# A change to a kernel

A Trainium2 kernel in Tile. Each change is traced through the code before it is run; then its result is given, and at the end why.

## The inputs

From the reference program:

~~~python
kernel_name = 'mk_adaln_attn_ffn_d1_seqx_r4_c9ca4f'
~~~

The reference program's inputs, by name, type and shape:

~~~text
x: float32 [4, 512, 512]
fside_BxSxS_0: float32 [4, 512, 512]
cond_512: float32 [4, 128]
L0_cond_w: float32 [512]
L0_cond_u: float32 [512]
L0_attn_ln1_g: float32 [512]
L0_attn_ln1_b: float32 [512]
L0_attn_ln2_g: float32 [512]
L0_attn_ln2_b: float32 [512]
L0_attn_tm_w: float32 [512]
L0_attn_tm_u: float32 [512]
L0_attn_tm_mu_r: float32 [512]
L0_attn_tm_mu_k: float32 [512]
L0_attn_tm_mu_v: float32 [512]
L0_attn_tm_Wr: float32 [512, 512]
L0_attn_tm_Wk: float32 [512, 512]
L0_attn_tm_Wv: float32 [512, 512]
L0_attn_tm_Wout: float32 [512, 512]
L0_attn_cm_mu_r: float32 [512]
L0_attn_cm_mu_k: float32 [512]
L0_attn_cm_Wr: float32 [512, 512]
L0_attn_cm_Wk: float32 [512, 512]
L0_attn_cm_Wv: float32 [512, 512]
L0_cond2_w: float32 [512]
L0_cond2_u: float32 [512]
L0_ffn_gate_w: float32 [32, 512]
L0_ffn_gate_bias: float32 [32]
L0_ffn_fc1_w: float32 [256, 512]
L0_ffn_fc2_w: float32 [512, 256]
L0_ffn_w1: float32 [32, 256, 256]
L0_ffn_w2: float32 [32, 256, 256]
L0_ffn_shared_up_w: float32 [1024, 512]
L0_ffn_shared_down_w: float32 [512, 1024]
~~~

## The kernel

This version passes the check below.

~~~python
import math
from contextlib import ExitStack
import concourse.bass as bass
import concourse.tile as tile
from concourse import mybir
from concourse._compat import with_exitstack
from concourse.masks import make_identity, make_upper_triangular
F32 = mybir.dt.float32
AF = mybir.ActivationFunctionType
ALU = mybir.AluOpType
AX = mybir.AxisListType
P = 128
B = 4
T = 512
C = 512
NC = C // P
E = 32
G = 4
EG = E // G
NT = T // P
BIG = 3.0e38
K = 8
NI = B * NT
ROWS = B * T
REGION = ROWS + P
PAIRS = 80
MIXED = 16
WIDTH = 256 + E + 1
SUMS = 4
EXP30 = math.exp(30.0)
UNIT = NC * T
VECS = [
    "L0_cond_w", "L0_cond_u", "L0_cond2_w", "L0_cond2_u",
    "L0_attn_ln1_g", "L0_attn_ln1_b", "L0_attn_ln2_g", "L0_attn_ln2_b", "L0_attn_tm_u",
    "L0_attn_tm_mu_r", "L0_attn_tm_mu_k", "L0_attn_tm_mu_v", "L0_attn_cm_mu_r", "L0_attn_cm_mu_k",
]
@with_exitstack
def model_kernel(ctx: ExitStack, tc: tile.TileContext, a: dict, out: bass.AP):
    nc = tc.nc
    const = ctx.enter_context(tc.tile_pool(name="const", bufs=1))
    keep = ctx.enter_context(tc.tile_pool(name="keep", bufs=1))
    dram = ctx.enter_context(tc.tile_pool(name="dram", bufs=1, space=bass.MemoryType.DRAM))
    big = keep.tile([P, 16 * UNIT], F32, tag="big", name="big")
    def views(first, n, count):
        o = first * UNIT
        return [big[:, o + i * n : o + (i + 1) * n] for i in range(count)]
    class Ring:
        def __init__(self, all_views):
            self.all, self.i = all_views, -1
        def __call__(self):
            self.i += 1
            return self.all[self.i % len(self.all)]
    def chunked(v, n=NC):
        return v.rearrange("p (c t) -> p c t", c=n)
    done = [None]
    def product(dst, lhs, rhs, n):
        for k in range(n):
            done[0] = nc.tensor.matmul(dst, lhsT=lhs(k), rhs=rhs(k), start=(k == 0), stop=(k == n - 1))
    ab = ctx.enter_context(ExitStack())
    psum = ab.enter_context(tc.tile_pool(name="psum", bufs=4, space=bass.MemoryType.PSUM))
    cpool = ab.enter_context(tc.tile_pool(name="cpool", bufs=1))
    bp = ab.enter_context(tc.tile_pool(name="bpool", bufs=1))
    def acc_tile():
        return psum.tile([P, 2, T], F32, tag="ps", name="ps")
    used = 0
    def ring(n, count, chunks=None):
        nonlocal used
        vs = [big[:, used + i * n : used + (i + 1) * n] for i in range(count)]
        used += n * count
        return Ring([chunked(v, chunks) for v in vs] if chunks else vs)
    y_ring = ring(UNIT, 3, NC)
    w_ring = ring(UNIT, 3, NC)
    m_ring = ring(UNIT, 3, NC)
    d_ring = ring(UNIT, 2, NC)
    g_ring = ring(UNIT, 1, NC)
    r_ring = ring(2 * T, 2, 2)
    h_ring = ring(UNIT, 1, NC)
    z_ring = ring(UNIT, 1, NC)
    z_ring.all.append(cpool.tile([P, NC, T], F32, tag="z", name="z"))
    step_rings = {"fnum": ring(T, 2), "euv": ring(T, 1)}
    assert used <= 16 * UNIT
    lat_ring = Ring([cpool.tile([P, NT, WIDTH], F32, tag=f"lat{i}", name="lat") for i in range(2)])
    side = cpool.tile([P, 10 * T], F32, tag="side", name="side")
    at = 0
    for tag, n, count in (("ekx", 2 * T, 2), ("k", T, 2), ("fden", T, 2), ("eu", T, 1), ("inv", T, 1)):
        step_rings[tag] = Ring([side[:, at + i * n : at + (i + 1) * n] for i in range(count)])
        at += n * count
    step_rings["k"].all += ring(T, 1).all
    assert used <= 16 * UNIT
    zero = z_ring.all[0].rearrange("p c t -> p (c t)")
    z_again = {0: y_ring.all[1], 1: y_ring.all[2], 2: y_ring.all[1]}
    sh_own = bp.tile([P, NC, T], F32, tag="sh", name="sh")
    shs = [[sh_own, chunked(views(13, UNIT, 1)[0])], [sh_own, chunked(side[:, :UNIT])]]
    halves_at = [views(9, 2 * T, 4), views(9, 2 * T, 1) + [side[:, UNIT + i * 2 * T : UNIT + (i + 1) * 2 * T] for i in range(3)]]
    bases = [[[chunked(v, 2) for v in vs[:2]], [chunked(v, 2) for v in vs[2:]]] for vs in halves_at]
    ET = mybir.EngineType
    written = ctx.enter_context(ExitStack())
    written.enter_context(tc.manual_schedule(engines={ET.PE, ET.SP, ET.DVE, ET.Activation}))
    first_k = step_rings["k"]()
    nc.sync.dma_start(first_k, a["side"][0, 0])
    vec = const.tile([P, len(VECS) * NC], F32, tag="vec", name="vec")
    nc.sync.dma_start(vec, a["vecs"])
    temb = const.tile([B, P], F32, tag="temb", name="temb")
    nc.sync.dma_start(temb, a["cond"])
    first_y = y_ring()
    for h in range(2):
        nc.sync.dma_start(
            first_y[:, 2 * h : 2 * h + 2, :], a["x"][0, 2 * h : 2 * h + 2].rearrange("c p t -> p c t")
        )
    ones = const.tile([P, P], F32, tag="ones", name="ones")
    nc.vector.memset(ones, 1.0)
    ident = const.tile([P, P], F32, tag="ident", name="ident")
    make_identity(nc, ident)
    def exps():
        nc.scalar.preload_act_table_set("natural_log_exp_and_others")
    exps()
    def col(name, c):
        i = VECS.index(name) * NC + c
        return vec[:, i : i + 1]
    def cols(name):
        i = VECS.index(name) * NC
        return vec[:, i : i + NC]
    ews = {}
    for cond in ("L0_cond", "L0_cond2"):
        ew = ews[cond] = const.tile([P, NC], F32, tag=cond + "ew", name="ew")
        nc.scalar.activation(ew, cols(cond + "_w"), AF.Exp)
        nc.scalar.activation(ew, ew, AF.Exp, scale=-1.0)
    tm_ub = const.tile([P, NC], F32, tag="tm_ub", name="tm_ub")
    nc.gpsimd.tensor_scalar(tm_ub, cols("L0_attn_tm_u"), math.log(1e8), None, ALU.add)
    own_g, prior_g, own_b = {}, {}, {}
    for which, mus in (("ln1", ("tm_mu_k", "tm_mu_v", "tm_mu_r")), ("ln2", ("cm_mu_k", "cm_mu_r"))):
        for mu in mus:
            own_g[mu] = const.tile([P, NC], F32, tag=mu + "g", name="own_g")
            prior_g[mu] = const.tile([P, NC], F32, tag=mu + "p", name="prior_g")
            own_b[mu] = const.tile([P, NC], F32, tag=mu + "b", name="own_b")
            m, g, b = (cols("L0_attn_" + n) for n in (mu, which + "_g", which + "_b"))
            nc.gpsimd.tensor_tensor(own_g[mu], m, g, ALU.mult)
            nc.gpsimd.tensor_tensor(own_b[mu], m, b, ALU.mult)
            nc.gpsimd.tensor_scalar(prior_g[mu], m, -1.0, 1.0, ALU.mult, ALU.add)
            nc.gpsimd.tensor_tensor(prior_g[mu], prior_g[mu], g, ALU.mult)
    def time_factor():
        tsum = const.tile([B, 1], F32, tag="tsum", name="tsum")
        nc.vector.tensor_reduce(tsum, temb, axis=AX.X, op=ALU.add)
        diagonal = const.tile([B, B], F32, tag="diagonal", name="diagonal")
        nc.vector.tensor_scalar(diagonal, ident[:B, :B], tsum, None, ALU.mult)
        ps = acc_tile()
        nc.tensor.matmul(ps[:, 0, :B], lhsT=ones[:B, :], rhs=diagonal, start=True, stop=True)
        tf = const.tile([P, B], F32, tag="tf", name="tf")
        nc.scalar.activation(tf, ps[:, 0, :B], AF.Sigmoid)
        tf_decay = const.tile([P, B], F32, tag="tf_decay", name="tf_decay")
        nc.vector.tensor_scalar(tf_decay, tf, 0.5, 0.5, ALU.mult, ALU.add)
        for cond, ew in ews.items():
            dec = decays[cond] = const.tile([P, B, NC], F32, tag=cond + "decay", name="decay")
            nc.vector.tensor_tensor(
                dec, ew.unsqueeze(1).to_broadcast([P, B, NC]), tf_decay.unsqueeze(2).to_broadcast([P, B, NC]), ALU.mult
            )
            rests[cond] = const.tile([P, B, NC], F32, tag=cond + "rest", name="rest")
            less = const.tile([P, B, NC], F32, tag=cond + "less", name="less")
            nc.vector.tensor_scalar(less, dec, -1.0, 1.0, ALU.mult, ALU.add)
            nc.vector.scalar_tensor_tensor(rests[cond], dec, 1.0, less, ALU.add, ALU.mult)
        nc.vector.tensor_scalar(tf_neg, tf, -0.2, -0.8, ALU.mult, ALU.add)
    decays, rests = {}, {}
    tf_neg = const.tile([P, B], F32, tag="tf_neg", name="tf_neg")
    eps = const.tile([P, 1], F32, tag="eps", name="eps")
    nc.vector.memset(eps, 1e-5)
    mean_w = const.tile([P, P], F32, tag="mean_w", name="mean_w")
    nc.vector.memset(mean_w, 1.0 / C)
    tiny = const.tile([P, 1], F32, tag="tiny", name="tiny")
    nc.vector.memset(tiny, 1e-30)
    before = const.tile([P, P], F32, tag="before", name="before")
    make_upper_triangular(nc, before, 1.0, diag=False)
    upto = const.tile([E, E], F32, tag="upto", name="upto")
    make_upper_triangular(nc, upto, 1.0, diag=True)
    lower = const.tile([P, G, G], F32, tag="lower", name="lower")
    nc.vector.memset(lower, 0.0)
    for g in range(1, G):
        nc.vector.memset(lower[:, g, 0:g], 1.0)
    def numbers(tag, p, n, step, base=0, pool=const):
        t = pool.tile([p, n], F32, tag=tag, name=tag)
        nc.gpsimd.iota(t, [[step, n]], base=base, channel_multiplier=0, allow_small_or_imprecise_dtypes=True)
        return t
    region = numbers("region", P, E, REGION, 1)
    token = const.tile([P, NI], F32, tag="token", name="token")
    nc.gpsimd.iota(token, [[P, NI]], base=0, channel_multiplier=1, allow_small_or_imprecise_dtypes=True)
    seen = const.tile([P, E], F32, tag="seen", name="seen")
    nc.vector.memset(seen, 0.0)
    x_dram = dram.tile([E * REGION + 3 * P, WIDTH], F32, tag="x_dram", name="x_dram")
    sum_dram = [dram.tile([ROWS + P, 256], F32, tag=f"sum{i}", name=f"sum{i}") for i in range(SUMS)]
    z_dram = [dram.tile([NC, P, T], F32, tag=f"z{b}", name=f"z{b}") for b in range(B)]
    base_dram = [dram.tile([NC, P, T], F32, tag=f"base{b}", name=f"base{b}") for b in range(B)]
    ekx_dram = [dram.tile([NC, P, 2, T], F32, tag=f"ekx{b}", name=f"ekx{b}") for b in range(B)]
    def wkv(b, cond, dst, first):
        summed = first and b == 0
        def tmp(tag):
            return step_rings[tag]()
        def load(c):
            if first and b == c == 0:
                return first_k
            k = tmp("k")
            nc.sync.dma_start(k, a["side"][b, c])
            if first:
                return k
            ekx = tmp("ekx").rearrange("p (i t) -> p i t", i=2)
            nc.sync.dma_start(ekx, ekx_dram[b][c])
            return k, ekx
        def chunk(c):
            if first:
                return ahead.pop(0), tmp("ekx").rearrange("p (i t) -> p i t", i=2)
            return ahead.pop(0)
        def exp_k(k, ekx):
            if first:
                nc.scalar.activation(ekx[:, 1, :], k, AF.Exp)
        def exp_u(c, k):
            eu = tmp("eu")
            nc.scalar.activation(eu, k, AF.Exp, bias=col(cond + "_u", c))
            return eu
        def finish():
            c, den, num, inv = behind.pop()
            nc.vector.tensor_tensor(den, den, inv, ALU.mult)
            nc.vector.scalar_tensor_tensor(num, inv, 1e8, num, ALU.min, ALU.mult)
            nc.vector.scalar_tensor_tensor(dst[:, c, :], den, -2.0, num, ALU.add, ALU.mult)
        depth = 2 if first else 1
        ahead, behind = [load(c) for c in range(depth)], []
        yield
        k, ekx = chunk(0)
        exp_k(k, ekx)
        eu = exp_u(0, k)
        if summed:
            time_factor()
        nc.scalar.activation(dst, dst, AF.Sigmoid)
        exps()
        yield
        for c in range(NC):
            decb = decays[cond][:, b, c : c + 1].to_broadcast([P, T])
            if c + depth < NC:
                ahead.append(load(c + depth))
            ek, ekv = ekx[:, 0, :], ekx[:, 1, :]
            if first:
                nc.vector.tensor_scalar(ek, ekv, EXP30, None, ALU.min)
                nc.vector.scalar_tensor_tensor(ekv, ekv, EXP30, k, ALU.min, ALU.mult)
                nc.sync.dma_start(ekx_dram[b][c], ekx)
            den, num = tmp("fden"), tmp("fnum")
            for f, data in ((den, ek), (num, ekv)):
                nc.vector.tensor_tensor_scan(f, decb, data, 0.0, ALU.mult, ALU.add)
                nc.scalar.activation(
                    f[:, : T - 1], f[:, : T - 1], AF.Identity, scale=rests[cond][:, b, c : c + 1]
                )
            euv = tmp("euv")
            nc.vector.scalar_tensor_tensor(euv, eu, EXP30, k, ALU.min, ALU.mult)
            if behind:
                finish()
            if c + 1 < NC:
                next_k, next_ekx = chunk(c + 1)
                exp_k(next_k, next_ekx)
            yield
            for f in (den, num):
                nc.vector.tensor_tensor_scan(f[:, ::-1], decb, f[:, ::-1], 0.0, ALU.mult, ALU.add)
            nc.vector.scalar_tensor_tensor(den, eu, EXP30, den, ALU.min, ALU.add)
            inv = tmp("inv")
            nc.scalar.activation(inv, den, AF.Ln, bias=tiny)
            nc.scalar.activation(inv, inv, AF.Exp, scale=-1.0)
            if summed:
                ps = acc_tile()[:, 0, :]
                nc.tensor.matmul(ps, lhsT=ident, rhs=euv, start=True, stop=False)
                nc.tensor.matmul(ps, lhsT=ident, rhs=num, start=False, stop=True)
            else:
                ps = num
                nc.vector.tensor_tensor(num, num, euv, ALU.add)
            nc.vector.scalar_tensor_tensor(num, ps, tf_neg[:, b : b + 1], dst[:, c, :], ALU.mult, ALU.mult)
            behind.append((c, den, num, inv))
            if c + 1 < NC:
                k, ekx = next_k, next_ekx
                eu = exp_u(c + 1, k)
            yield
        finish()
        yield
    ys, zs = {}, {}
    def first_wkv(b):
        y = ys[b] = y_ring() if b else first_y
        if b:
            nc.sync.dma_start(y, a["x"][b].rearrange("c p t -> p c t"))
        yield from wkv(b, "L0_cond", y, True)
    def second_wkv(b):
        z = zs[b] = z_ring()
        nc.gpsimd.dma_start(z, base_dram[b][:, :, :].rearrange("c p t -> p c t"))
        yield from wkv(b, "L0_cond2", z, False)
        if b + 1 < B:
            nc.gpsimd.dma_start(z_dram[b][:, :, :].rearrange("c p t -> p c t"), z)
        yield
    halves = [slice(0, NC // 2), slice(NC // 2, NC)]
    def over(v):
        return v.unsqueeze(1).to_broadcast([P, NC // 2, T])
    def layernorm(src, which, *mus, lone=False):
        sq = h_ring()
        def add_up(dst, v):
            nc.vector.tensor_tensor(dst, v[:, halves[0], :], v[:, halves[1], :], ALU.add)
            nc.vector.tensor_tensor(dst[:, 0, :], dst[:, 0, :], dst[:, 1, :], ALU.add)
        def mean(i, v, n):
            product(ps[:, i, :], lambda k: mean_w, lambda k: v[:, k, :], n)
        if not lone:
            add_up(sq[:, halves[0], :], src)
            yield
        ps = acc_tile()
        mean(0, *((src, NC) if lone else (sq, 1)))
        yield
        xc = d_ring()
        for s in halves:
            nc.vector.tensor_tensor(xc[:, s, :], src[:, s, :], over(ps[:, 0, :]), ALU.subtract)
            nc.scalar.activation(sq[:, s, :], xc[:, s, :], AF.Square)
        if not lone:
            yield
            add_up(sq[:, halves[0], :], sq)
        mean(1, sq, NC if lone else 1)
        yield
        rstd = cpool.tile([P, T], F32, tag="rstd", name="rstd")
        nc.scalar.activation(rstd, ps[:, 1, :], AF.Ln, bias=eps)
        nc.scalar.activation(rstd, rstd, AF.Exp, scale=-0.5)
        step = sq[:, 0, :]
        nc.vector.scalar_tensor_tensor(step, ps[:, 1, :], eps, rstd, ALU.add, ALU.mult)
        nc.vector.scalar_tensor_tensor(step, step, -0.5, rstd, ALU.mult, ALU.mult)
        nc.vector.scalar_tensor_tensor(rstd, step, 1.5, rstd, ALU.add, ALU.mult)
        for s in halves:
            nc.vector.tensor_tensor(xc[:, s, :], xc[:, s, :], over(rstd), ALU.mult)
        yield
        ms = []
        for mu in mus:
            m = m_ring()
            nc.scalar.copy(m[:, :, 0], own_b[mu])
            for c in range(NC):
                nc.scalar.activation(
                    m[:, c, 1:], xc[:, c, : T - 1], AF.Identity,
                    bias=col(f"L0_attn_{which}_b", c), scale=prior_g[mu][:, c : c + 1],
                )
                nc.vector.scalar_tensor_tensor(
                    m[:, c, :], xc[:, c, :], own_g[mu][:, c : c + 1], m[:, c, :], ALU.mult, ALU.add
                )
            ms.append(m)
            yield
        return ms
    tm = ["tm_Wk", "tm_Wv", "tm_Wr", "tm_Wout"]
    cm = ["cm_Wr", "cm_Wk", "cm_Wv"]
    both = tm[:3] + cm[:1] + tm[3:] + cm[1:]
    coming = iter(tm + both + both + both + cm)
    here = []
    def load_weights():
        name = next(coming, None)
        if name:
            here.append((name, w_ring()))
            nc.sync.dma_start(here[-1][1], a[name])
    def dense(name, m):
        while len(here) < 3:
            n = len(here)
            load_weights()
            if len(here) == n:
                break
        loaded, w = here.pop(0)
        assert loaded == name
        got = []
        for s in halves:
            ps = acc_tile()
            for k in range(NC):
                for i in range(2):
                    f = s.start + i
                    done[0] = nc.tensor.matmul(
                        ps[:, i, :], lhsT=w[:, k, f * P : (f + 1) * P], rhs=m[:, k, :],
                        start=(k == 0), stop=(k == NC - 1),
                    )
            got.append((s, ps))
            yield
        return got
    def time_mix(b):
        y = ys[b]
        mk, mv, mr = yield from layernorm(y, "ln1", "tm_mu_k", "tm_mu_v", "tm_mu_r", lone=b < 2)
        g = g_ring()
        for s, ps in (yield from dense("tm_Wk", mk)):
            for i in range(2):
                c = s.start + i
                nc.scalar.activation(g[:, c, :], ps[:, i, :], AF.Sigmoid, bias=tm_ub[:, c : c + 1])
        exps()
        yield
        for s, ps in (yield from dense("tm_Wv", mv)):
            nc.vector.tensor_tensor(g[:, s, :], g[:, s, :], ps, ALU.mult)
        yield
        for s, ps in (yield from dense("tm_Wr", mr)):
            r = r_ring()
            nc.scalar.activation(r, ps, AF.Sigmoid)
            nc.vector.tensor_tensor(g[:, s, :], g[:, s, :], r, ALU.mult)
        exps()
        yield
        for s, ps in (yield from dense("tm_Wout", g)):
            nc.vector.tensor_tensor(y[:, s, :], y[:, s, :], ps, ALU.add)
        yield
        add_to_base(b, y)
        yield
    def add_to_base(b, v):
        nc.gpsimd.dma_start(base_dram[b][:, :, :].rearrange("c p t -> p c t"), v, accum_op=ALU.add)
    def channel_mix(b):
        mr, mk = yield from layernorm(ys[b], "ln2", "cm_mu_r", "cm_mu_k")
        gate = d_ring()
        for s, ps in (yield from dense("cm_Wr", mr)):
            nc.scalar.activation(gate[:, s, :], ps, AF.Sigmoid)
        exps()
        yield
        k2 = g_ring()
        for s, ps in (yield from dense("cm_Wk", mk)):
            nc.scalar.activation(k2[:, s, :], ps, AF.Relu)
            nc.scalar.activation(k2[:, s, :], k2[:, s, :], AF.Square)
        yield
        for s, ps in (yield from dense("cm_Wv", k2)):
            nc.vector.tensor_tensor(gate[:, s, :], gate[:, s, :], ps, ALU.mult)
        yield
        add_to_base(b, gate)
        yield
    fg = bp.tile([P, NC, 256 + E], F32, tag="fg", name="fg")
    gate_b = const.tile([P, E], F32, tag="gate_b", name="gate_b")
    def load_router():
        nc.sync.dma_start(fg[:, :, :256], a["fc1"])
        nc.sync.dma_start(fg[:, :, 256:], a["gate_w"])
        nc.sync.dma_start(gate_b, a["gate_b"].to_broadcast([P, E]))
    def small(tag, shape, dtype=F32, bufs=1):
        return bp.tile([P, *shape], dtype, tag=tag, name=tag, bufs=bufs)
    def route(b):
        z = zs[b]
        score = small("score", [NT, E])
        lats = lat_ring()
        for t in range(0, NT, 2):
            ps = acc_tile()
            for i in range(2):
                o = (t + i) * P
                product(ps[:, i, : 256 + E], lambda k: z[:, k, o : o + P], lambda k: fg[:, k, :], NC)
            nc.scalar.activation(score[:, t : t + 2, :], ps[:, :, 256 : 256 + E], AF.Sigmoid)
            if t and b == 0:
                exps()
            nc.scalar.copy(lats[:, t : t + 2, :256], ps[:, :, :256])
        sb = small("sb", [NT * G, EG])
        nc.vector.tensor_tensor(
            sb.rearrange("p (t g) e -> p t (g e)", t=NT), score,
            gate_b.unsqueeze(1).to_broadcast([P, NT, E]), ALU.add,
        )
        top = small("top", [NT * G, EG])
        for i in range(NT * G):
            nc.vector.max(out=top[:, i, :], in_=sb[:, i, :])
        gs = small("gs", [NT, G])
        nc.vector.tensor_tensor(
            gs.rearrange("p t g -> p (t g)"), top[:, :, 0], top[:, :, 1], ALU.add
        )
        other = gs.unsqueeze(2).to_broadcast([P, NT, G, G])
        own = gs.unsqueeze(3).to_broadcast([P, NT, G, G])
        ahead = small("ahead", [NT, G, G])
        equal = small("equal", [NT, G, G])
        nc.vector.tensor_tensor(ahead, other, own, ALU.is_gt)
        nc.vector.tensor_tensor(equal, other, own, ALU.is_equal)
        nc.vector.tensor_tensor(
            equal, equal, lower.unsqueeze(1).to_broadcast([P, NT, G, G]), ALU.mult
        )
        nc.vector.tensor_tensor(ahead, ahead, equal, ALU.add)
        rank = small("rank", [NT * G])
        nc.vector.tensor_reduce(
            rank, ahead.rearrange("p t g j -> p (t g) j"), axis=AX.X, op=ALU.add
        )
        on = small("on", [NT * G])
        nc.vector.tensor_scalar(on, rank, 2.0, None, ALU.is_lt)
        off = small("off", [NT * G])
        nc.vector.tensor_scalar(off, on, -1.0, BIG, ALU.add, ALU.mult)
        nc.vector.tensor_tensor(sb, sb, on.unsqueeze(2).to_broadcast([P, NT * G, EG]), ALU.mult)
        nc.vector.tensor_tensor(sb, sb, off.unsqueeze(2).to_broadcast([P, NT * G, EG]), ALU.add)
        sbt = sb.rearrange("p (t g) e -> p t (g e)", t=NT)
        top8 = small("top8", [NT, 8])
        left = small("left", [NT, E])
        for t in range(NT):
            nc.vector.max(out=top8[:, t, :], in_=sbt[:, t, :])
            nc.vector.match_replace(
                out=left[:, t, :], in_to_replace=top8[:, t, :], in_values=sbt[:, t, :],
                imm_value=-1.1 * BIG,
            )
        mask = small("mask", [NT, E])
        nc.vector.tensor_tensor(mask, left, sbt, ALU.not_equal)
        prior = small("prior", [NT, E])
        for t in range(NT):
            last = seen if t == 0 else prior[:, t - 1, :]
            nc.vector.tensor_copy(prior[:, t, :], seen) if t == 0 else nc.vector.tensor_tensor(
                prior[:, t, :], last, mask[:, t - 1, :], ALU.add
            )
        nc.vector.tensor_tensor(seen, prior[:, NT - 1, :], mask[:, NT - 1, :], ALU.add)
        yield
        norm = small("norm", [NT])
        cw = small("cw", [NT, E])
        nc.vector.tensor_tensor(cw, mask, score, ALU.mult)
        nc.vector.tensor_reduce(norm, cw, axis=AX.X, op=ALU.add)
        nc.vector.reciprocal(norm, norm)
        nc.vector.scalar_tensor_tensor(
            lats[:, :, 256 : 256 + E], cw, 2.5, norm.unsqueeze(2).to_broadcast([P, NT, E]), ALU.mult, ALU.mult
        )
        ps = acc_tile()
        flat = ps[:, 0, : NT * E]
        nc.tensor.matmul(
            flat, lhsT=before, rhs=mask.rearrange("p t e -> p (t e)"), start=True, stop=False
        )
        nc.tensor.matmul(
            flat, lhsT=ones, rhs=prior.rearrange("p t e -> p (t e)"), start=False, stop=True
        )
        rows = small("rows", [NT, E])
        nc.vector.tensor_tensor(
            rows, flat.rearrange("p (t e) -> p t e", t=NT),
            region.unsqueeze(1).to_broadcast([P, NT, E]), ALU.add,
        )
        nc.vector.tensor_tensor(rows, rows, mask, ALU.mult)
        eight = small("eight", [NT, K])
        for t in range(NT):
            nc.vector.max(out=eight[:, t, :], in_=rows[:, t, :])
        index = small("index", [NT * K], mybir.dt.uint32, bufs=2)
        nc.vector.tensor_scalar(index, eight.rearrange("p t k -> p (t k)"), -1.0, None, ALU.add)
        yield
        for t in range(NT):
            i = b * NT + t
            s = nc.gpsimd.tensor_copy(lats[:, t, 256 + E : 257 + E], token[:, i : i + 1])
            tc.add_manual_dep(
                s.ins, done[0].ins.name,
                mybir.DependencyInfo(mybir.DependencyClass.Sync, mybir.DependencyReason.DATA),
                reason="a tile's scatters at a time",
            )
            for k in range(K):
                i = t * K + k
                s = nc.gpsimd.indirect_dma_start(
                    out=x_dram[:, :],
                    out_offset=bass.IndirectOffsetOnAxis(ap=index[:, i : i + 1], axis=0),
                    in_=lats[:, t, :],
                    in_offset=None,
                    bounds_check=E * REGION - 1,
                )
                tc.declare_no_dep(s.ins, group="scatter", reason="no two write one row")
                tc.add_to_no_dep_group("scatter", s.ins)
            yield
    pieces = iter([(n, q, i) for g in range(2) for q in range(2) for n in ("up", "down") for i in range(2)])
    sw_here = []
    def shared_ahead():
        while len(sw_here) < 3:
            piece = next(pieces, None)
            if piece is None:
                break
            n, q, i = piece
            w = bp.tile([P, NC, 2 * P], F32, tag="sw", name="sw", bufs=3)
            nc.sync.dma_start(w, a[n][q][:, :, i * 2 * P : (i + 1) * 2 * P])
            sw_here.append(w)
    def shared_weights():
        shared_ahead()
        return sw_here.pop(0)
    def shared(g):
        rows = (2 * g, 2 * g + 1)
        z = []
        for b in rows:
            if b + 1 < B:
                z.append(z_again[b])
                nc.sync.dma_start(z[-1], z_dram[b][:, :, :].rearrange("c p t -> p c t"))
            else:
                z.append(zs[b])
        shared_ahead()
        yield
        sh, base = shs[g], bases[g]
        stores = []
        def store():
            for i, j in stores:
                engine = nc.scalar if g and j else nc.sync
                engine.dma_start(base_dram[rows[i]][halves[j]].rearrange("c p t -> p c t"), base[i][j])
            stores.clear()
        for q in range(2):
            for s in halves:
                w = shared_weights()
                for i in range(2):
                    ps = acc_tile()
                    for f in range(2):
                        product(ps[:, f, :], lambda k: w[:, k, f * P : (f + 1) * P], lambda k: z[i][:, k, :], NC)
                    nc.scalar.activation(sh[i][:, s, :], ps, AF.Relu)
                    nc.scalar.activation(sh[i][:, s, :], sh[i][:, s, :], AF.Square)
                yield
            for j, s in enumerate(halves):
                w = shared_weights()
                if q == 0:
                    for i in range(2):
                        nc.sync.dma_start(base[i][j], base_dram[rows[i]][s].rearrange("c p t -> p c t"))
                for i in range(2):
                    ps = acc_tile()
                    for f in range(2):
                        product(ps[:, f, :], lambda k: w[:, k, f * P : (f + 1) * P], lambda k: sh[i][:, k, :], NC)
                    nc.vector.tensor_tensor(base[i][j], base[i][j], ps, ALU.add)
                store()
                if q == 1:
                    stores += [(0, j), (1, j)]
                yield
        store()
    def load_experts(unit):
        v = big[:, unit * UNIT : (unit + 1) * UNIT].rearrange("p (e w n) -> p e w n", e=2, w=2)
        for i, n in enumerate(("w1", "w2")):
            nc.sync.dma_start(v[:, :, i, :], a[n][2 * unit : 2 * unit + 2].rearrange("e p k c -> p e (k c)"))
    def clear_tails():
        zeros = bp.tile([P, WIDTH], F32, tag="zeros", name="zeros")
        nc.vector.memset(zeros, 0.0)
        nc.gpsimd.iota(
            zeros[:, 256 + E : 257 + E], [[0, 1]], base=ROWS, channel_multiplier=1,
            allow_small_or_imprecise_dtypes=True,
        )
        for i in range(3):
            if i < 2:
                spare = x_dram[E * REGION : E * REGION + 2 * P, :].rearrange("(p j) n -> j p n", j=2)[i]
            else:
                spare = x_dram[E * REGION + 2 * P :, :]
            s = nc.scalar.dma_start(spare, zeros)
            tc.declare_no_dep(s.ins, group="scatter", reason="no two write one row")
            tc.add_to_no_dep_group("scatter", s.ins)
        yield
        ps = acc_tile()
        nc.tensor.matmul(ps[:1, 0, :E], lhsT=ones[:, 0:1], rhs=seen, start=True, stop=True)
        tail = bp.tile([1, E], F32, tag="tail", name="tail")
        nc.vector.tensor_tensor(tail, ps[:1, 0, :E], region[:1, :], ALU.add)
        ends = bp.tile([1, E], mybir.dt.int32, tag="ends", name="ends")
        nc.vector.tensor_scalar(ends, tail, -1.0, None, ALU.add)
        yield
        for e in range(E):
            _, (row,) = nc.values_load_multi_w_load_instructions(
                ends[0:1, e : e + 1], engines=[mybir.EngineType.SP], min_val=0, max_val=E * REGION,
                skip_runtime_bounds_check_because="a region has room for every row and a slot's tail",
            )
            s = nc.sync.dma_start(x_dram[bass.ds(row, P), :], zeros)
            tc.declare_no_dep(s.ins, group="scatter", reason="no two write one row but with zeros")
            tc.add_to_no_dep_group("scatter", s.ins)
            if e % 4 == 3:
                yield
    def slot_table():
        single_no = numbers("single_no", E, 2 * MIXED, 1, pool=bp)
        pair_no = numbers("pair_no", E, PAIRS, 1, pool=bp)
        pair_row = numbers("pair_row", 1, PAIRS, 2 * P, pool=bp)
        full = numbers("full", E, ROWS // P, P, pool=bp)
        evens = numbers("evens", E, MIXED, 2, pool=bp)
        ps = acc_tile()
        nc.tensor.matmul(ps[:E, 0, 0:1], lhsT=seen, rhs=ones[:, 0:1], start=True, stop=True)
        count = bp.tile([E, 1], F32, tag="count", name="count")
        nc.vector.tensor_copy(count, ps[:E, 0, 0:1])
        filled = bp.tile([E, ROWS // P], F32, tag="filled", name="filled")
        nc.vector.tensor_scalar(filled, full, count, None, ALU.is_lt)
        kinds = bp.tile([E, 2], F32, tag="kinds", name="kinds")
        halves_of = filled.rearrange("e (n i) -> e i n", i=2)
        tiles = bp.tile([E, 2], F32, tag="tiles", name="tiles")
        nc.vector.tensor_reduce(tiles, halves_of, axis=AX.X, op=ALU.add)
        nc.vector.tensor_tensor(kinds[:, 0:1], tiles[:, 0:1], tiles[:, 1:2], ALU.subtract)
        nc.vector.tensor_copy(kinds[:, 1:2], tiles[:, 1:2])
        room = bp.tile([E, 1], F32, tag="room", name="room")
        nc.vector.tensor_scalar(room, kinds[:, 1:2], -2.0 * P, float(REGION), ALU.mult, ALU.add)
        behind = bp.tile([E, 1], F32, tag="behind", name="behind")
        nc.vector.tensor_scalar(behind, kinds[:, 1:2], 2.0 * P, None, ALU.mult)
        yield
        ps = acc_tile()
        nc.tensor.matmul(ps[:E, 0, 0:2], lhsT=upto, rhs=kinds, start=True, stop=True)
        nc.tensor.matmul(ps[:E, 1, 0:1], lhsT=ones[:E, :E], rhs=kinds[:, 0:1], start=True, stop=True)
        end = bp.tile([E, 3], F32, tag="end", name="end")
        nc.vector.tensor_copy(end[:, 0:2], ps[:E, 0, 0:2])
        nc.vector.tensor_copy(end[:, 2:3], ps[:E, 1, 0:1])
        mixed = bp.tile([E, MIXED], F32, tag="mixed", name="mixed")
        nc.vector.tensor_scalar(mixed, evens, end[:, 2:3], None, ALU.is_lt)
        first = bp.tile([E, 1], F32, tag="first", name="first")
        nc.vector.tensor_reduce(first, mixed, axis=AX.X, op=ALU.add)
        nc.vector.tensor_tensor(end[:, 1:2], end[:, 1:2], first, ALU.add)
        past = bp.tile([E, PAIRS], F32, tag="past", name="past")
        nc.vector.tensor_scalar(past, pair_no, end[:, 1:2], None, ALU.is_ge)
        past_1 = bp.tile([E, 2 * MIXED], F32, tag="past_1", name="past_1")
        nc.vector.tensor_scalar(past_1, single_no, end[:, 0:1], None, ALU.is_ge)
        begin = bp.tile([E, 1], F32, tag="begin", name="begin")
        nc.vector.tensor_tensor(begin, end[:, 0:1], kinds[:, 0:1], ALU.subtract)
        own_1 = bp.tile([E, 2 * MIXED], F32, tag="own_1", name="own_1")
        nc.vector.scalar_tensor_tensor(own_1, single_no, begin, past_1, ALU.is_ge, ALU.subtract)
        yield
        ps = acc_tile()
        nc.tensor.matmul(ps[:1, 0, :PAIRS], lhsT=ones[:E, 0:1], rhs=past, start=True, stop=True)
        nc.tensor.matmul(ps[:1, 0, P : P + PAIRS], lhsT=room, rhs=past, start=True, stop=True)
        nc.tensor.matmul(ps[:1, 1, : 2 * MIXED], lhsT=ones[:E, 0:1], rhs=past_1, start=True, stop=True)
        nc.tensor.matmul(ps[:1, 1, P : P + 2 * MIXED], lhsT=behind, rhs=own_1, start=True, stop=True)
        expert = bp.tile([1, PAIRS], F32, tag="expert", name="expert")
        nc.vector.tensor_scalar(expert, ps[:1, 0, :PAIRS], float(E - 1), None, ALU.min)
        row = bp.tile([1, PAIRS], F32, tag="row", name="row")
        nc.vector.tensor_scalar(first[:1, :], first[:1, :], -2.0 * P, None, ALU.mult)
        nc.vector.scalar_tensor_tensor(row, pair_row, first[:1, :], ps[:1, 0, P : P + PAIRS], ALU.add, ALU.add)
        nc.vector.tensor_scalar(row, row, float(E * REGION), None, ALU.min)
        expert_1 = bp.tile([1, MIXED, 2], F32, tag="expert_1", name="expert_1")
        row_1 = bp.tile([1, MIXED, 2], F32, tag="row_1", name="row_1")
        flat = lambda v: v.rearrange("o n i -> o (n i)")
        nc.vector.tensor_copy(flat(expert_1), ps[:1, 1, : 2 * MIXED])
        nc.vector.scalar_tensor_tensor(
            flat(row_1), flat(expert_1), float(REGION), ps[:1, 1, P : P + 2 * MIXED], ALU.mult, ALU.add
        )
        spare_1 = bp.tile([1, MIXED, 2], F32, tag="spare_1", name="spare_1")
        nc.vector.tensor_scalar(spare_1, expert_1, float(E), 2.0 * P, ALU.is_equal, ALU.mult)
        nc.vector.tensor_tensor(row_1, row_1, spare_1, ALU.add)
        nc.vector.tensor_scalar(flat(expert_1), flat(expert_1), float(E - 1), None, ALU.min)
        for i in range(2):
            for got, of_pair, off in ((expert_1, expert, 0.0), (row_1, row, float(i * P))):
                g, pair = got[:, :, i], of_pair[:, :MIXED]
                nc.vector.scalar_tensor_tensor(g, g, -off, pair, ALU.add, ALU.subtract)
                nc.vector.tensor_tensor(g, g, mixed[:1, :], ALU.mult)
                nc.vector.scalar_tensor_tensor(g, g, off, pair, ALU.add, ALU.add)
        for (w, c, x), e, r in ((where, expert, row), (where_1, flat(expert_1), flat(row_1))):
            nc.vector.tensor_scalar(w, e, float(UNIT // 2), None, ALU.mult)
            nc.vector.tensor_scalar(c, e, 256.0, None, ALU.add)
            nc.vector.tensor_copy(x, r)
    def tables(n, tag):
        return [const.tile([1, n], mybir.dt.int32, tag=tag + i, name=tag + i) for i in "wcx"]
    where, where_1 = tables(PAIRS, "where_"), tables(2 * MIXED, "single_")
    W1 = {b: first_wkv(b) for b in range(B)}
    W2 = {b: second_wkv(b) for b in range(B)}
    TM = {b: time_mix(b) for b in range(B)}
    CM = {b: channel_mix(b) for b in range(B)}
    R = {b: route(b) for b in range(B)}
    S = {g: shared(g) for g in range(2)}
    def run(*steps):
        for g in steps:
            next(g, None)
    def clear_sum(i, j):
        s = sum_dram[i]
        if j < 2:
            nc.sync.dma_start(s[j * ROWS // 2 : (j + 1) * ROWS // 2, :].rearrange("(p r) n -> p (r n)", p=P), zero)
        else:
            nc.sync.dma_start(s[ROWS:, :], zero[:, :256])
    sums = iter([(i, j) for j in range(3) for i in range(SUMS)])
    def begin_base(b):
        nc.sync.dma_start(base_dram[b][:, :, :], a["x"][b])
    w1, w2, t, c, r, sh = W1, W2, TM, CM, R, S
    nc.gpsimd.memset(zero, 0.0)
    run(*[w1[0]] * 7, w1[1], w1[0], w1[0], w1[0], w1[1], w1[0])
    for _ in range(3):
        load_weights()
    begin_base(0)
    run(t[0], w1[1], t[0], w1[1], t[0], t[0], t[0], t[0], t[0], t[0])
    run(w1[1], w1[1], t[0], t[0], t[0])
    run(w1[1], w1[1], t[0], t[0], t[0])
    run(w1[1], w1[2], w1[1], w1[1])
    begin_base(1)
    run(t[1], t[0], t[0], t[1], t[0], w1[2], w1[2], w1[2], t[1], t[1], t[0], t[1], t[1], t[0])
    c3 = c[B - 1]
    def together(t, c, then, *fill):
        left = list(fill)
        def f(n):
            for _ in range(n):
                run(*left.pop(0))
                part = next(sums, None)
                if part:
                    clear_sum(*part)
        run(c, t, t)
        f(1)
        run(t, c, t, t)
        f(1)
        run(c)
        f(1)
        run(c)
        f(1)
        run(t, t, t)
        f(1)
        run(*[c] * 5)
        f(1)
        run(t)
        f(1)
        run(t, t)
        f(1)
        run(c)
        if then is not c3:
            run(then)
            f(2)
            run(then, c, c, then, t)
            f(1)
            run(then, t, c, c, c)
            f(2)
            run(then, then, then, then, c, c)
        else:
            f(2)
            run(c, c, t, then, then, then, t)
            f(1)
            run(c, c, c, then)
            f(2)
            run(then, then, then, r[1], sh[0], c, c)
        assert not left
    a1, a2, a3 = w1[2], w1[3], w2[0]
    together(
        t[1], c[0], t[2],
        [a1], [a1], [a1], [a1], [a1], [a1, a2], [a1, a2], [a2], [a2], [a2], [a2], [a2], [a2],
    )
    begin_base(2)
    a1, a2 = w1[3], w2[0]
    together(
        t[2], c[1], t[3],
        [a1], [a1, a2], [a1], [a2, a2], [a2], [a2], [a2], [a2], [a2], [a2], [a2], [a2, a2], [],
    )
    begin_base(3)
    load_router()
    a1, a2 = w2[1], r[0]
    together(
        t[3], c[2], c[3],
        [a1], [a2], [a1, a1], [a1], [a1], [a1], [a1], [a1], [a1, a2], [a1], [a1, a1, sh[0]], [a2], [a2],
    )
    run(c[3], c[3], w2[2], c[3], c[3], c[3], r[0], w2[2], w2[2], c[3], w2[2], r[1], c[3], c[3], r[0], w2[2], w2[2])
    run(w2[2], w2[2], c[3], c[3])
    written.close()
    units = iter([3, 4, 5, 6, 7, 8, 11, 12, 0, 14, 15, 2, 13, 10, 1, 9])
    clear, table = clear_tails(), slot_table()
    with tc.manual_schedule(engines={ET.PE, ET.SP}):
        def piece(g, *steps):
            run(sh[g], *steps)
            load_experts(next(units))
        a1, a2 = w2[2], w2[3]
        run(clear)
        load_experts(next(units))
        piece(0, r[1], a1, a1, a1, a1)
        piece(0, r[1], a2)
        piece(0, r[1], r[2], a2, a2, a2)
        piece(0, r[1], r[2], a2, a2)
        piece(0, r[2], a2, a2)
        piece(0, r[2], a2, a2, a2)
        piece(0, r[2], a2, r[3], sh[1])
        run(sh[0])
        piece(1, r[2], r[3])
        piece(1, r[3], clear, table)
        piece(1, r[3], clear, clear, table)
        piece(1, r[3], clear, clear, table)
        piece(1, r[3], clear, clear)
        piece(1, clear, clear)
        piece(1)
        piece(1, sh[1])
    for g in (clear, table):
        assert next(g, "end") == "end"
    for g in (*W1.values(), *W2.values(), *TM.values(), *CM.values(), *R.values(), *S.values()):
        assert next(g, "end") == "end"
    ab.close()
    with (
        tc.tile_pool(name="epool", bufs=2, reuse_waits="tile") as ep,
    ):
        slot_psum = ExitStack()
        eps_ = slot_psum.enter_context(
            tc.tile_pool(name="epsum", bufs=2, space=bass.MemoryType.PSUM, reuse_waits="tile")
        )
        def table(t, at, n, engine, most):
            _, got = nc.values_load_multi_w_load_instructions(
                t[0:1, at : at + n], engines=[engine], min_val=0, max_val=most,
                skip_runtime_bounds_check_because="the table is clamped when it is made",
            )
            return got
        def of_pair(which, i, engine, most):
            if i < MIXED:
                return table(where_1[which], 2 * i, 2, engine, most)
            return table(where[which], i, 1, engine, most) * 2
        def fetch(i):
            xg = ep.tile([P, 2, WIDTH], F32, tag="xg", name="xg", bufs=6)
            rows = of_pair(2, i, ET.SP, E * REGION)
            if i < MIXED:
                for j, row in enumerate(rows):
                    nc.sync.dma_start(xg[:, j, :], x_dram[bass.ds(row, P), :])
            else:
                nc.sync.dma_start(xg, x_dram[bass.ds(rows[0], 2 * P), :].rearrange("(p j) n -> p j n", j=2))
            return xg
        def tile4(tag, shape, bufs=2):
            return ep.tile([P, *shape], F32, tag=tag, name=tag, bufs=bufs)
        def turn(src, tag):
            ps = eps_.tile([P, 2, 2, P], F32, tag=tag, name=tag)
            for j in range(2):
                for k in range(2):
                    nc.tensor.transpose(ps[:, k, j, :], src[:, j, k * P : (k + 1) * P], ident)
            return ps
        def weights(at, of, k):
            return big[:, bass.ds(at + (of * 2 + k) * 256, 256)]
        def rows_times(src, at, of, tag):
            ps = eps_.tile([P, 2, 256], F32, tag=tag, name=tag)
            for j in range(2):
                for k in range(2):
                    nc.tensor.matmul(
                        ps[:, j, :], lhsT=src[:, k, j, :], rhs=weights(at[j], of, k),
                        start=(k == 0), stop=(k == 1),
                    )
            return ps
        def inner(src, w):
            ps = eps_.tile([P, 2, 2, P], F32, tag="h_ps", name="h_ps")
            for m in range(2):
                for k in range(2):
                    nc.tensor.matmul(
                        ps[:, m, :, :], lhsT=w[:, k, m * P : (m + 1) * P], rhs=src[:, k, :, :],
                        start=(k == 0), stop=(k == 1),
                    )
            return ps
        def slots(i, xg):
            ps = turn(xg, "xt_ps")
            xt = tile4("xt", [2, 2, P])
            if i < MIXED:
                nc.vector.tensor_copy(xt, ps)
            else:
                nc.scalar.copy(xt, ps)
                w1 = tile4("w1", [2, 256])
                o = of_pair(0, i, ET.Activation, (E - 1) * (UNIT // 2))[0]
                nc.scalar.copy(w1.rearrange("p k n -> p (k n)"), big[:, bass.ds(o, 512)])
            yield
            at = of_pair(0, i, ET.PE, (E - 1) * (UNIT // 2))
            h = tile4("ht", [2, 2, P])
            if i < MIXED:
                ps = rows_times(xt, at, 0, "h_ps")
                r = tile4("hr", [2, 256])
                nc.scalar.activation(r, ps, AF.Relu)
                yield
                ps = turn(r, "ht_ps")
                nc.scalar.activation(h, ps, AF.Square)
            else:
                ps = inner(xt, w1)
                r = tile4("hr", [2, 256])
                nc.scalar.activation(r, ps.rearrange("p m j r -> p m (j r)"), AF.Relu)
                yield
                nc.vector.tensor_tensor(h.rearrange("p m j r -> p m (j r)"), r, r, ALU.mult)
            yield
            ps = rows_times(h, at, 1, "y_ps")
            y = tile4("yo", [2, 256], bufs=6)
            index = ep.tile([P, 2], mybir.dt.uint32, tag="index", name="index", bufs=9)
            nc.vector.tensor_copy(index, xg[:, :, 256 + E])
            for j, column in enumerate(of_pair(1, i, ET.DVE, 256 + E - 1)):
                nc.vector.tensor_scalar(y[:, j, :], ps[:, j, :], xg[:, j, bass.ds(column, 1)], None, ALU.mult)
                nc.gpsimd.indirect_dma_start(
                    out=sum_dram[(2 * i + j) % SUMS][:, :],
                    out_offset=bass.IndirectOffsetOnAxis(ap=index[:, j : j + 1], axis=0),
                    in_=y[:, j, :], in_offset=None,
                    bounds_check=ROWS + P - 1, compute_op=ALU.add,
                )
            yield
        live = []
        with tc.manual_schedule(engines={ET.DVE}):
            for i in range(PAIRS + 3):
                if i < PAIRS:
                    live.append(slots(i, fetch(i)))
                for s in live:
                    next(s, None)
                if len(live) > 3:
                    live.pop(0)
        slot_psum.close()
        fc2 = tile4("fc2", [2, C], bufs=1)
        nc.sync.dma_start(fc2, a["fc2"])
        base = []
        for b in range(B):
            base.append(tile4(f"base{b}", [NC, T], bufs=1) if b + 1 < B else chunked(views(13, UNIT, 1)[0]))
            if b + 1 < B:
                nc.sync.dma_start(base[b], base_dram[b][:, :, :].rearrange("c p t -> p c t"))
        got = Ring([v.rearrange("p (t n) -> p t n", t=NT) for v in views(1, NT * 256, 4 * SUMS)])
        lat_t = Ring([chunked(v, 2) for v in views(10, 2 * T, 2)])
        res_ring = Ring([chunked(v, 2) for v in views(11, 2 * T, 4)])
        with tc.tile_pool(name="fpsum", bufs=2, space=bass.MemoryType.PSUM, reuse_waits="tile") as fps:
            for b in range(B):
                parts = []
                for s in sum_dram:
                    g = got()
                    nc.sync.dma_start(g, s[b * T : (b + 1) * T, :].rearrange("(t p) n -> p t n", p=P))
                    parts.append(g)
                if b + 1 == B:
                    nc.sync.dma_start(base[b], base_dram[b][:, :, :].rearrange("c p t -> p c t"))
                while len(parts) > 1:
                    for i in range(len(parts) // 2):
                        nc.vector.tensor_tensor(parts[i], parts[i], parts.pop(), ALU.add)
                ps = fps.tile([P, 2, T], F32, tag="lt", name="lt")
                for t in range(NT):
                    for k in range(2):
                        nc.tensor.transpose(
                            ps[:, k, t * P : (t + 1) * P], parts[0][:, t, k * P : (k + 1) * P], ident
                        )
                yl = lat_t()
                nc.scalar.copy(yl, ps)
                for j in range(2):
                    ps = fps.tile([P, 2, T], F32, tag="ps", name="ps")
                    for i in range(2):
                        o = (2 * j + i) * P
                        product(ps[:, i, :], lambda k: fc2[:, k, o : o + P], lambda k: yl[:, k, :], 2)
                    res = res_ring()
                    nc.vector.tensor_tensor(res, base[b][:, 2 * j : 2 * j + 2, :], ps, ALU.add)
                    nc.sync.dma_start(out[b, 2 * j : 2 * j + 2].rearrange("c p t -> p c t"), res)
def kernel(**inputs):
    import numpy as np
    import concourse.bacc as bacc
    from concourse.bass_utils import run_bass_kernel_spmd
    inp = {k: np.asarray(v) for k, v in inputs.items()}
    def chunks(m):
        return m.reshape(-1, P, m.shape[-1]).transpose(1, 0, 2)
    arrays = {
        "x": inp["x"].transpose(0, 2, 1).reshape(B, NC, P, T),
        "side": inp["fside_BxSxS_0"].transpose(0, 2, 1).reshape(B, NC, P, T),
        "cond": inp["cond_512"],
        "vecs": np.concatenate([inp[n].reshape(NC, P).T for n in VECS], axis=1),
        "gate_w": chunks(inp["L0_ffn_gate_w"].T),
        "gate_b": inp["L0_ffn_gate_bias"].reshape(1, E),
        "up": np.stack([chunks(m.T) for m in np.split(inp["L0_ffn_shared_up_w"], 2, axis=0)]),
        "down": np.stack([chunks(m.T) for m in np.split(inp["L0_ffn_shared_down_w"], 2, axis=1)]),
        "fc1": chunks(inp["L0_ffn_fc1_w"].T),
        "fc2": chunks(inp["L0_ffn_fc2_w"].T),
        "w1": inp["L0_ffn_w1"].transpose(0, 2, 1).reshape(E, 2, P, 256).transpose(0, 2, 1, 3),
        "w2": inp["L0_ffn_w2"].transpose(0, 2, 1).reshape(E, 2, P, 256).transpose(0, 2, 1, 3),
    }
    for n in ("tm_Wr", "tm_Wk", "tm_Wv", "tm_Wout", "cm_Wr", "cm_Wk", "cm_Wv"):
        arrays[n] = chunks(inp["L0_attn_" + n].T)
    nc = bacc.Bacc("TRN2", target_bir_lowering=False, num_devices=1)
    feed, args = {}, {}
    for n, v in arrays.items():
        feed[f"in_{n}"] = np.ascontiguousarray(v)
        args[n] = nc.dram_tensor(f"in_{n}", v.shape, mybir.dt.from_np(v.dtype), kind="ExternalInput").ap()
    out = nc.dram_tensor("out_0", (B, NC, P, T), F32, kind="ExternalOutput").ap()
    with tile.TileContext(nc) as tc:
        model_kernel(tc, args, out)
    r = run_bass_kernel_spmd(nc, [feed], core_ids=[0])
    got = r.results[0]["out_0"]
    return np.ascontiguousarray(got.reshape(B, C, T).transpose(0, 2, 1))
~~~

## The check

Each version is built for the chip and then run in the instruction-level simulator with its race detector on. The run must end, and the outputs must be finite and agree with the reference within bounds. A version can fail by a data race, a semaphore race, a deadlock, NaN or inf, wrong values, a read of memory that it has not written, or a refusal by the build. The simulator fills memory that was never written with NaN and refuses most reads of bytes that still belong to an earlier tile. Tile gives a tile its slot at its first write; tiles of one tag take their slots in the order in which the code first writes them, while other ready work may be reordered; a deadlock over slots is found when the kernel is built.

## Change 1, to the kernel above

~~~diff
--- before.py
+++ after.py
@@ -791,7 +791,7 @@
     a1, a2 = w2[1], r[0]
     together(
         t[3], c[2], c[3],
-        [a1], [a2], [a1, a1], [a1], [a1], [a1], [a1], [a1], [a1, a2], [a1], [a1, a1, sh[0]], [a2], [a2],
+        [a1], [a1], [a1], [a1], [a2], [a1], [a1], [a1], [a1, a1], [a1, a2], [a1, a1, sh[0]], [a2], [a2],
     )
     run(c[3], c[3], w2[2], c[3], c[3], c[3], r[0], w2[2], w2[2], c[3], w2[2], r[1], c[3], c[3], r[0], w2[2], w2[2])
     run(w2[2], w2[2], c[3], c[3])
~~~

### Trace

1. The diff has one hunk: the `*fill` list of the third `together(t[3], c[2], c[3], ...)`. It shifts when `a1` (`w2[1]`) and `a2` (`r[0]`) advance. Touched through them: psum tag `ps` (4 slots of 2 banks each), `step_rings`, `z_ring`, `lat_ring`, the bufs=1 `small` tags, and ScalarE's table order. No shape or index changes.

2. Counts. `f` pops 13 groups on the `c3` path: eight times f(1), then 2, 1, 2. The new list has 13 groups, so `assert not left` holds. `a1` in the old list: 1+2+1+1+1+1+1+1+1+2 = 12. In the new one: 1+1+1+1+1+1+1+2+1+2 = 12. `a2` is 4 in both, and `sh[0]` stays in group 11. `second_wkv` yields 1+1+8+1+1 = 12 times. `route` yields 2+4 = 6: four here and two in the following `run`. The generator end asserts are met.

3. New positions. After group 4, `w2[1]` has done 4 steps in both versions. After groups 5 to 8 it stands at 4, 5, 6, 7, against 5, 6, 7, 8 before. After group 9 both are at 9. `r[0]` step 1 moves from group 2 to group 5, and step 2 from group 9 to group 10. Its first scatters stay in groups 12 and 13.

4. Could `route`'s first step find no PSUM slot at group 5? `t[3]` had 8 calls in the second `together`, so its layernorm (5 yields plus 3 mus) is finished. `run(c, t, t)`: c does `add_up`; t writes two `tm_Wk` tiles. `run(t, c, t, t)`: the Sigmoids release those two, c writes its layernorm `ps` (L), and t writes two `tm_Wv` tiles, giving 3 live. Two `run(c)` calls keep L. `run(t, t, t)`: the multiply frees the `tm_Wv` pair and two `tm_Wr` tiles are written. Live at group 5: L and two `tm_Wr`, so 3.

5. `route` then writes one tile into the fourth slot. Its readers are `nc.scalar.activation(score...)` and `nc.scalar.copy(lats...)`, both issued before the next `acc_tile()` write. The second tile takes that same released slot. Nothing the readers need lies behind the second product in program order. The old group 2 also had 3 live (L and two `tm_Wv`), so demand is equal, 4 at peak. No cycle on slots arises.

6. Group 6 is the tight place: after five c calls, two `tm_Wr` and two `cm_Wr` tiles are live, which is 4. The group holds only `a1`; `w2[1]` has `summed` false, so it takes `ps = num` and no PSUM. Group 8 again has 4 live (two `cm_Wr`, two `tm_Wout`) and only `a1`.

7. Group 10 runs `route` step 2, which needs one tile for `flat`. Before it, `run(c)` consumed the `cm_Wr` pair, leaving two `tm_Wout` live. One of two free slots is used, and `rows` reads it at once.

8. Does `route` still read the right z? `zs[0]` is `z_ring.all[0]`, complete after 12 calls in the second `together`. `zs[1]` is the cpool tile. The next writer of `all[0]` is `w2[2]`, started after this `together`. `clear_sum` reads `zero` only in the first `together`: its 13 pops exhaust the 12 parts. `fg` and `gate_b` are written by `load_router()` beforehand.

9. `w2[1]` step 1 stays in group 1, so its load of `base_dram[1]` keeps its place after `add_to_base`. Its ring tiles are used by no other live wkv: `w1[3]` finished with 8+3 = 11 calls. `k`/`ekx` loads on SP wait only on work written earlier. The `z_dram[1]` store stays in group 11, along with the start of `sh[0]`.

10. ScalarE tables: at group 5, `route` runs Sigmoid, then `exps()`, then copy. c's Ln/Exp follow, with the exp set restored. The Trainium skill (ScalarE: Activation LUTs) says a compiler pass puts loads before activations that need them, so the moved Sigmoid cannot strand a wrong set.

11. `seen`, `prior` and `mask` are touched only by `route` here, and `r[1]` starts later. `done[0]` at the scatters in groups 12 and 13 names a matmul written after both moved steps, since dense calls intervene at unchanged places. `index` is written in group 10, before its first scatter.

12. The riskiest new access is `route`'s PSUM pair at group 5 with three tiles held across yields. It is closed by the fourth slot being read by `nc.scalar.copy(lats...)` before the second product. The rest is reordering between independent generators, whose dependencies Tile tracks. The forecast is a pass.

Verdict before the run: it passes the check (chance of passing: 95 in 100).

### Result

The version passed the check.

## Why change 1 passed

A near version produced NaN or inf:

~~~text
NonfiniteError: z1_172 has 262144 nan elements, 100%
~~~

From that version to this one:

~~~diff
--- before.py
+++ after.py
@@ -792,5 +792,5 @@
     together(
         t[3], c[2], c[3],
-        [a1], [a1], [a1], [a1], [a2], [a1], [a1], [a1], [a1, a1], [a1, a2], [a1, sh[0]], [a1, a2], [a2],
+        [a1], [a1], [a1], [a1], [a2], [a1], [a1], [a1], [a1, a1], [a1, a2], [a1, a1, sh[0]], [a2], [a2],
     )
     run(c[3], c[3], w2[2], c[3], c[3], c[3], r[0], w2[2], w2[2], c[3], w2[2], r[1], c[3], c[3], r[0], w2[2], w2[2])
~~~

The most fragile point is group 11 of the fill list, `[a1, a1, sh[0]]`. `shared(0)` starts by loading `z_dram[0]` and `z_dram[1]` into `z_again`. The only write of `z_dram[1]` is the store at the end of `second_wkv(1)`, made on the twelfth call of `w2[1]`: 11 yields come from `wkv`, then one follows the store.

In the passing version groups 1 to 10 give `a1` 4+0+3+2+1 = 10 calls. The two in group 11 make 12, and `run(*left.pop(0))` issues them before `sh[0]`, so the load is written after the store. The kernel before the change also reached 12 there.

The near version has `[a1, sh[0]], [a1, a2]`: only 11 calls precede `sh[0]`, and the store is written in group 12. The total is still 12, so the end asserts hold. The message says `z1_172 has 262144 nan elements, 100%`; NC·P·T = 4·128·512 = 262144, the whole of the tensor named `z1`.

The deciding rule comes from the code and the language: Tile orders accesses as they are written, so a read written before its only producer does not wait for it. The check's NaN fill then exposes the read.

On a chip. No chip run of this version is shown, and a pass in the simulator leaves that open.

The trace in hindsight. The forecast was right. Step 9 touched the deciding place: "The `z_dram[1]` store stays in group 11, along with the start of `sh[0]`". With step 2's count of 12 calls this gives nearly the whole reason, but it never sets down that both `a1` calls stand before `sh[0]` inside the group, nor that `shared(0)` loads `z_dram[1]`. Step 12 instead named the PSUM pair at group 5 as the riskiest access. The recounted occupancy of 3 live tiles plus one agrees with the code, and the pass settles that slot doubt for the build.

To carry over. When calls of a generator are moved between groups of a hand-written schedule, find the call that makes each DRAM store and count that it comes before the first load that needs its data, including the order inside one group; equal totals do not show this.
